# A change to a kernel

A Trainium2 kernel in raw Bass. Each change is traced through the code before it is run; then its result is given, and at the end why.

## The inputs

From the reference program:

~~~python
kernel_name = 'mk_sandwich_d1_jaxref_r8_e8cfbd'
_drawn_inputs = setup_inputs
def setup_inputs(seed: int=0):
    np.random.seed(seed)
    _w = jnp.asarray
    def _L0_attn_setup():
        import jax, jax.numpy as jnp
        import numpy as np
        NUM_HEADS = 16
        key = jax.random.key(seed)
        ks = jax.random.split(key, 11)
        B, S, D = (4, 128, 128)
        M = 128
        hd = D // NUM_HEADS
        s = 0.02
        return {'x': jax.random.normal(ks[0], (B, S, D), jnp.float32), 'Wq': jax.random.normal(ks[1], (D, D), jnp.float32) * s, 'bq': jax.random.normal(ks[2], (D,), jnp.float32) * s, 'Wk': jax.random.normal(ks[3], (D, D), jnp.float32) * s, 'bk': jax.random.normal(ks[4], (D,), jnp.float32) * s, 'Wv': jax.random.normal(ks[5], (D, D), jnp.float32) * s, 'bv': jax.random.normal(ks[6], (D,), jnp.float32) * s, 'Wo': jax.random.normal(ks[7], (D, D), jnp.float32) * s, 'bo': jax.random.normal(ks[8], (D,), jnp.float32) * s, 'rel_k': jax.random.normal(ks[9], (2 * M + 1, hd), jnp.float32), 'rel_v': jax.random.normal(ks[10], (2 * M + 1, hd), jnp.float32)}
    _L0_attn_in = _L0_attn_setup()
    def _L0_ffn_setup():
        import jax, jax.numpy as jnp
        import numpy as np
        E = 16
        H = 128
        F = 256
        TOP_K = 1
        B, S = (2, 128)
        key = jax.random.key(seed)
        ks = jax.random.split(key, 7)
        s = 0.02
        return {'hidden_states': jax.random.normal(ks[0], (B, S, H), jnp.float32), 'w_router': jax.random.normal(ks[1], (E, H), jnp.float32) * s, 'gate_up_proj': jax.random.normal(ks[2], (E, H, 2 * F), jnp.float32) * s, 'down_proj': jax.random.normal(ks[3], (E, F, H), jnp.float32) * s, 'w_gate': jax.random.normal(ks[4], (F, H), jnp.float32) * s, 'w_up': jax.random.normal(ks[5], (F, H), jnp.float32) * s, 'w_down': jax.random.normal(ks[6], (H, F), jnp.float32) * s}
    _L0_ffn_in = _L0_ffn_setup()
    _d = {'L0_attn_x': _L0_attn_in['x'], 'L0_attn_Wq': _L0_attn_in['Wq'], 'L0_attn_bq': _L0_attn_in['bq'], 'L0_attn_Wk': _L0_attn_in['Wk'], 'L0_attn_bk': _L0_attn_in['bk'], 'L0_attn_Wv': _L0_attn_in['Wv'], 'L0_attn_bv': _L0_attn_in['bv'], 'L0_attn_Wo': _L0_attn_in['Wo'], 'L0_attn_bo': _L0_attn_in['bo'], 'L0_attn_rel_k': _L0_attn_in['rel_k'], 'L0_attn_rel_v': _L0_attn_in['rel_v'], 'L0_ffn_w_router': _L0_ffn_in['w_router'], 'L0_ffn_gate_up_proj': _L0_ffn_in['gate_up_proj'], 'L0_ffn_down_proj': _L0_ffn_in['down_proj'], 'L0_ffn_w_gate': _L0_ffn_in['w_gate'], 'L0_ffn_w_up': _L0_ffn_in['w_up'], 'L0_ffn_w_down': _L0_ffn_in['w_down']}
    _x0 = _d['L0_attn_x']
    _d['L0_attn_x'] = jax.random.normal(jax.random.fold_in(jax.random.key(seed), 1), (16, 512, 128), dtype=_x0.dtype)
    del _x0
    return _d
def setup_inputs(seed=0):
    import zlib
    import numpy as np
    out = dict(_drawn_inputs(seed))
    spreads = {}
    factors = {'L0_attn_bq': 3.688, 'L0_attn_Wk': 4.338, 'L0_attn_bk': 8.0}
    for name, (base, spread) in spreads.items():
        noise = np.random.default_rng([zlib.crc32(name.encode()), seed]).standard_normal(out[name].shape)
        drawn = base * np.exp(spread * noise) if base else spread * noise
        out[name] = jnp.asarray(drawn.astype(out[name].dtype))
    for name, factor in factors.items():
        out[name] = (out[name] * factor).astype(out[name].dtype)
    return out
~~~

## The kernel

This version passes the check below. Parts that the changes do not touch are left out, as marked.

~~~python
# ... lines 1 to 4 stand in the diff
F32 = mybir.dt.float32
F16 = mybir.dt.float16
I32 = mybir.dt.int32
U32 = mybir.dt.uint32
ACT = mybir.ActivationFunctionType
ALU = mybir.AluOpType
AX = mybir.AxisListType
B, S, D = 16, 512, 128
H, HD = 16, 8
M = 128
NP = B // 2
P = 128
NT = S // P
E, F = 16, 256
TOK = B * S
TILES = TOK // P
UNITS = 2 * NP
SORTED = TILES + E
EPS = 1e-5
NU, NS, NB = 4, 4, 8
TERMS = ((0, 0), (0, 1), (1, 0))
ROWS_TERM = 3 * HD
ROWS_HEAD = ROWS_TERM + 2
ROWS_REL = NU * ROWS_TERM
ROWS_CON = 4 * ROWS_HEAD
NE8 = 8
SLOTS = 2 * NT * NT * NS
# ... lines 32 to 38 left out
NEAR_BLOCKS = ((0, 2), (0, 3), (1, 4), (2, 4))
NEAR_OUT = (2 * P, P, 0, 0)
Z_W, Z_0 = 384, 255
def attention(nc, out, x, Wq, bq, Wk, bk, Wv, bv, Wo, bo, rel_k, rel_v, w_router, gate_up, down, w_gate, w_up, w_down):
    ctx = ExitStack()
    outer = ExitStack()
    def dram(name, shape, dt):
        return nc.dram_tensor(name, shape, dt, kind="Internal").ap()
# ... lines 47 to 54 left out
    xs_d = dram("xs_d", [SORTED * P, ROW], F32)
    ysh_d = dram("ysh_d", [SORTED * P, D], F32)
    x2T_d = dram("x2T_d", [UNITS, P, S], F32)
    with outer:
        def osb(name, shape, dt):
            return outer.enter_context(nc.sbuf_tensor(name, shape, dt))
        ident = osb("ident", [P, P], F32)
        sgu = osb("sgu", [P, 2 * F], F32)
        sdn = osb("sdn", [P, 2, D], F32)
        ones = osb("ones", [P, P], F32)
        iota_e = osb("iota_e", [P, E], F32)
        owner = osb("owner", [P, E], F32)
        WE = osb("WE", [P, E, 2 * F + 2 * D], F32)
        c15 = osb("c15", [P, NT], F32)
# ... lines 69 to 76 stand in the diff
    if k == 1:
        return eng.tensor_scalar(root[:].bitcast(I32), half[:].bitcast(I32), 1, None, ALU.logical_shift_right)
    return eng.tensor_scalar(root[:].bitcast(I32), root[:].bitcast(I32), -1.0, float(0x5F3759DF - (1 << 22)), ALU.mult, ALU.add)
def newton_step(eng, k, root, half, tmp, c15):
    if k % 4 == 0:
        return eng.tensor_tensor(tmp[:], root[:], root[:], ALU.mult)
    if k % 4 == 1:
        return eng.tensor_tensor(tmp[:], tmp[:], half[:], ALU.mult)
    if k % 4 == 2:
        return eng.tensor_tensor(tmp[:], c15[:], tmp[:], ALU.subtract)
    return eng.tensor_tensor(root[:], root[:], tmp[:], ALU.mult)
def attention_phase(nc, ctx, a):
    (x, Wq, bq, Wk, bk, Wv, bv, Wo, bo, rel_k, rel_v, w_router, w_gate, w_up, w_down) = (
        a[n] for n in "x Wq bq Wk bk Wv bv Wo bo rel_k rel_v w_router w_gate w_up w_down".split())
# ... lines 91 to 103 stand in the diff
    kb = sb("kb", [P, 3])
    vb = sb("vb", [P, 3, P])
    bo_s = sb("bo_s", [P, P])
# ... lines 107 to 118 stand in the diff
    we32 = WE[:].rearrange("p e n -> p (e n)")
    we16 = we32.bitcast(F16)
    n16 = NE8 * H * 32
    Qb = [we16[:, n16 * r:n16 * (r + 1)].rearrange("p (e h q) -> p e h q", e=NE8, h=H) for r in range(2)]
# ... lines 123 to 151 left out
    var2 = sb("var2", [P, NT])
    rstd2 = sb("rstd2", [P, NT])
    rtmp2 = sb("rtmp2", [P, NT])
# ... lines 155 to 182 left out
    unit_act = [w_flat[r][:, 4 * S:6 * S].rearrange("p (c n) -> p c n", c=2) for r in range(2)]
    unit_h = [w_flat[1][:, 2 * S * r:2 * S * (r + 1)].rearrange("p (c n) -> p c n", c=2) for r in range(2)]
    unit_y = [w_flat[r % 2][:, S * (6 + r // 2):S * (7 + r // 2)].rearrange("p (t d) -> p t d", t=NT) for r in range(4)]
    sc = [pb(f"sc{r}", [P, S]) for r in range(2)]
# ... lines 187 to 192 stand in the diff
             "qc_ld0 qc_ld1 kc_ld0 kc_ld1 kc_ld2 kc_ld3 s_done exp_done pv_done pv_ev rel_ev o_st "
             "o_ld o_step O_rdy op_ps ln_step x1_done xn2_done x2T_ps x2T_ev lg_ps lg_read lg_ev "
             "dve_passed pool_passed sp_passed root root2 top_step sg_done number_step sg_step xs_done oh_rdy cnt_ps cnt_read al_step spot_rdy z_st "
             "x2T_st unit_ld0 unit_ld1 unit_ld2 unit_ld3 unit_gu unit_silu unit_hid unit_dn unit_out unit_st0 unit_st1 unit_st2 unit_st3")
    s = {n: sem(n) for n in names.split()}
# ... lines 198 to 202 left out
    unit_st = [s[f"unit_st{r}"] for r in range(4)]
    def at_least(eng, name, value):
        if not (isinstance(value, int) and value <= 0):
            eng.wait_ge(s[name] if isinstance(name, str) else name, value)
# ... lines 207 to 212 left out
        for half in range(2):
            if slot - 64 * half in PREPARE_PE:
                shared.append(("prepare", half, PREPARE_PE[slot - 64 * half]))
        for half in range(2):
# ... lines 217 to 267 left out
    block = ctx.enter_context(nc.Block(no_gpsimd_drain=True))
    @block.sync
    def _(sp):
# ... lines 271 to 532 left out
        for u in range(4, 11):
            load_unit(u)
        store_x2T(NP - 1, 1)
# ... lines 536 to 541 stand in the diff
            k = in_.shape[0]
            return nc.tensor.transpose(out_, in_, ident[0:k, 0:k])
        def prep(n, b2, step, mix):
            c = 2 * n + b2
            if step == 0:
                pe.wait_ge(s["xn_done"], c + 1)
                for t in range(NT):
                    mm = transpose(mix[:, P * t:P * t + P], xn[:, t, :])
                mm.then_inc(s["xT_ps"], 1)
# ... lines 551 to 555 left out
            else:
                for t in range(NT):
                    mm = nc.tensor.matmul(mix[:, P * t:P * t + P], xnT[:, P * t:P * t + P], wvT[:], start=True, stop=True)
                mm.then_inc(s["v_ps"], 1)
# ... lines 560 to 564 left out
        for n in range(4):
            mm = transpose(sc[0][:, P * n:P * n + P], wraw[n])
        for n in range(4):
            mm = transpose(sc[1][:, P * n:P * n + P], gu_raw[n])
        for n in range(2):
            mm = transpose(mix[1][:, P * n:P * n + P], gu_raw[4 + n])
        mm = transpose(mix[1][:, 2 * P:2 * P + E], wr_raw)
# ... lines 572 to 686 left out
        for step in (1, 2, 3):
# ... lines 688 to 704 left out
        def gates_and_ups(u):
            pe.wait_ge(unit_ld[u % 4], 16 * (u // 4 + 1))
            for c in range(2):
                if u == 0:
                    pe.wait_ge(s["exp_done"], SLOTS * NP)
                    pe.wait_ge(s["pv_ev"], 2 * NT * NP)
                at_least(pe, "unit_hid", 2 * u + c - 1)
                nc.tensor.matmul(sc[c][:], sgu[:, P * c:P * c + P], unit_x[u % 4], start=True, stop=True)
                nc.tensor.matmul(pv[c][:], sgu[:, F + P * c:F + P * c + P], unit_x[u % 4], start=True, stop=True).then_inc(s["unit_gu"], 1)
        def downs(u):
            pe.wait_ge(s["unit_hid"], 2 * u + 2)
            if u == 0:
                pe.wait_ge(s["rel_ev"], 2 * NT * NP)
            at_least(pe, "unit_out", u - 1)
            for t in range(NT):
                for c in range(2):
                    mm = nc.tensor.matmul(rel[u % 2][:, P * t:P * t + P], unit_h[u % 2][:, c, P * t:P * t + P], sdn[:, c, :],
                                          start=(c == 0), stop=(c == 1), skip_group_check=True)
            mm.then_inc(s["unit_dn"], 1)
# ... lines 724 to 728 left out
        pe.wait_ge(s["cnt_read"], 2 * NP - 1)
# ... lines 730 to 733 left out
        finish(NP - 1, 1, 1, mix[0])
        downs(6)
        finish(NP - 1, 1, 2, mix[0])
# ... lines 737 to 746 stand in the diff
            c = 2 * n + b2
            if step == 0:
                act.wait_ge(s["xT_ps"], c + 1)
                at_least(act, "v_ps", c)
                nc.scalar.copy(xnT[:], mix[:]).then_inc(s["xnT_rdy"], 1)
# ... lines 752 to 772 left out
        for dst, src in ((wqT, sc[0][:, 0:P]), (wkT, sc[0][:, P:2 * P]), (wvT, sc[0][:, 2 * P:3 * P]), (woT, sc[0][:, 3 * P:4 * P]),
                         (sgu, sc[1][:]), (sdn, mix[1][:, 0:2 * P]), (wrT, mix[1][:, 2 * P:2 * P + E])):
# ... lines 775 to 792 left out
                at_least(act, "pv_done", SLOTS * i + 8 * (tile - 1))
# ... lines 794 to 799 left out
        def finish(n, b2, step, mix):
            c = 2 * n + b2
            if step == 0:
                act.wait_ge(s["x2T_ps"], c + 1)
                at_least(act, "lg_ps", c)
                at_least(act, "x2T_st", 16 * c)
                nc.scalar.copy(x2T[:], mix[:]).then_inc(s["x2T_ev"], 1)
            else:
                act.wait_ge(s["lg_ev"], c + 1)
                nc.scalar.activation(sg[:], lmax[:], ACT.Exp, scale=-1.0).then_inc(s["sg_done"], 1)
# ... lines 810 to 834 left out
        for step in range(1, 7):
            prep(0, 0, step, mix[0])
        by_head(0, 0, 0, range(H))
        for step in range(2):
            prep(0, 1, step, pv[0])
        by_head(0, 0, 1, range(H))
        for step in range(2, 7):
            prep(0, 1, step, pv[0])
        for half in range(2):
            by_head(0, 1, half, range(H))
        for step in range(7):
# ... lines 846 to 850 left out
        def silu(u):
            for c in range(2):
                act.wait_ge(s["unit_gu"], 2 * u + c + 1)
                at_least(act, "unit_hid", 2 * u + c - 3)
                nc.scalar.activation(unit_act[u % 2][:, c, :], sc[c][:], ACT.Silu).then_inc(s["unit_silu"], 1)
        def copy_y(u):
            act.wait_ge(s["unit_dn"], u + 1)
            at_least(act, unit_st[u % 4], 16 * NT * (u // 4))
            nc.scalar.copy(unit_y[u % 4].rearrange("p t d -> p (t d)"), rel[u % 2][:]).then_inc(s["unit_out"], 1)
# ... lines 860 to 866 left out
        finish(NP - 1, 1, 1, mix[0])
        copy_y(7)
        silu(8)
# ... lines 870 to 876 stand in the diff
        def link(ins):
            count[0] += 1
            ins.then_inc(s["dve_set"], 1)
            dve.wait_ge(s["dve_set"], count[0])
# ... lines 881 to 885 left out
        def moments(src, stats, mean_var, half, rs, base, step, part):
            if part == 0:
                for t in range(NT):
                    ins = nc.vector.bn_stats(stats[:, t, :], src[:, t, :])
                ins.then_inc(s[step], 1)
                return
            dve.wait_ge(s[step], base + 1)
            dve.sem_inc(s["dve_passed"], 1)
            for t in range(NT):
                ins = nc.vector.bn_aggr(mean_var[:, t, :], stats[:, t, :])
            ins.then_inc(s[step], 1)
# ... lines 897 to 899 left out
        def normalize(dst, src, mean_var, rs, root, roots):
            dve.wait_ge(s[root], NEWTON_STEPS * (roots + 1))
            for t in range(NT):
                ins = nc.vector.tensor_scalar(dst[:, t, :], src[:, t, :], mean_var[:, t, 0:1], rs[:, t:t + 1], ALU.subtract, ALU.mult)
            return ins
        def prep(n, b2, step, mix=None):
# ... lines 906 to 922 left out
        for step in range(3):
# ... lines 924 to 1057 left out
            def link(k, ins):
                ins.then_inc(s["al_step"], 1)
# ... lines 1060 to 1067 left out
                vec.tensor_copy(counted[:].rearrange("p a t e -> p (a t e)"), mix[:, 0:2 * NT * E]).then_inc(s["cnt_read"], 1)
# ... lines 1069 to 1152 left out
        for step in range(2):
# ... lines 1154 to 1165 left out
        for half in range(2):
            outputs(NP - 1, NT - 1, half)
        def hidden(u):
            for c in range(2):
                dve.wait_ge(s["unit_silu"], 2 * u + c + 1)
                at_least(dve, "unit_dn", u - 1)
                nc.vector.tensor_tensor(unit_h[u % 2][:, c, :], unit_act[u % 2][:, c, :], pv[c][:], ALU.mult).then_inc(s["unit_hid"], 1)
        last = NP - 1
        hidden_at = {14: 0, PLACE_STEPS: 1}
        for since, part in place_at[0]:
            if since >= SLOTS - FINISH[0]:
                place_tokens(last, 0, part, bank("finish", 0, 3))
                if part in hidden_at:
                    hidden(hidden_at[part])
        for u, steps in ((3, range(0, 6)), (4, range(6, 9)), (5, range(9, 13)), (7, range(13, 16))):
            for earlier in range({3: 2, 4: 4, 5: 5, 7: 6}[u], u + 1):
# ... lines 1182 to 1194 stand in the diff
        pool.memset(ident[:], 0.0).then_inc(ps_, 1)
        pool.memset(ones[:], 1.0).then_inc(ps_, 1)
        pool.wait_ge(ps_, 2)
        pool.affine_select(out=ident[:], in_=ident[:], compare_op=ALU.not_equal, fill=1.0, base=0,
                           pattern=[[-1, P]], channel_multiplier=1).then_inc(ps_, 1)
        pool.affine_select(out=tri, in_=ones[:], compare_op=ALU.is_gt, fill=0.0, base=0,
                           pattern=[[1, P]], channel_multiplier=-1).then_inc(ps_, 1)
        pool.tensor_copy(ones16[:], ones[:]).then_inc(ps_, 1)
        pool.affine_select(out=hmask[:], in_=ones[:, 0:H], compare_op=ALU.is_ge, fill=0.0, base=0,
                           pattern=[[-HD, H]], channel_multiplier=1).then_inc(ps_, 1)
        pool.wait_ge(ps_, 6)
        pool.tensor_copy(tri16[:], tri).then_inc(ps_, 1)
        pool.iota(tau_i[:], [[0, 1]], base=0, channel_multiplier=P).then_inc(ps_, 1)
        pool.affine_select(out=hmask[:], in_=hmask[:], compare_op=ALU.is_ge, fill=0.0, base=HD - 1,
                           pattern=[[HD, H]], channel_multiplier=-1).then_inc(ps_, 1)
        pool.iota(number_i[:], [[S, 2], [P, NT // 2]], base=1, channel_multiplier=1).then_inc(ps_, 1)
# ... lines 1211 to 1251 left out
        def split(n, b2):
            split_high(n, b2)
            split_rest(n, b2)
        def refine(root, ve, tmp, name, n):
            for k in range(NEWTON_STEPS):
                newton_step(pool, k, root, ve, tmp, c15).then_inc(s[name], 1)
                pool.wait_ge(s[name], NEWTON_STEPS * n + k + 1)
# ... lines 1259 to 1262 left out
        def root2(n, half, k):
            c = 2 * n + half
            pool.wait_ge(s["ln_step"], 12 * c + 6 * (k + 1))
            refine(rstd2, var2, rtmp2, "root2", 2 * c + k)
# ... lines 1267 to 1293 left out
        def zeros(buf, value=0.0):
            flat = buf[:].rearrange({5: "p a b c d -> p (a b c d)", 4: "p a b c -> p (a b c)", 3: "p a b -> p (a b)", 2: "p a -> p a"}[len(buf.shape)])
# ... lines 1296 to 1305 left out
        for n in range(3):
            pool.partition_all_reduce(bmax[:, n:n + 1], bnd[:, n:n + 1], P, bass.bass_isa.ReduceOp.max).then_inc(ps_, 1)
        pool.memset(vst[:, :, :, :, HD:HD + 1].rearrange("p a b c o -> p (a b) (c o)"), 1.0).then_inc(z, 1)
        for e in range(E):
            pool.memset(iota_e[:, e:e + 1], float(e - E)).then_inc(z, 1)
# ... lines 1311 to 1319 left out
        def scatter_unit(u):
            pool.wait_ge(s["unit_out"], u + 1)
            pool.wait_ge(s["z_st"], 2 * ZERO_STORES)
# ... lines 1323 to 1341 stand in the diff
BOUNDS_MAX = 13
SCALED = BOUNDS + 7
RPART_READY = SCALED + 7
# ... lines 1345 to 1347 left out
NEWTON_STEPS = 12
PLACE_STEPS = 27
# ... lines 1350 to 1363 left out
BY_HEAD = (1, 10, 6, 14)
OUTPUTS_AT = (5, 8)
FINISH = (85, 24)
# ... lines 1367 to 1639 stand in the diff
_OUTS = [((16, 512, 128), "float32")]
def kernel(**inputs):
    import numpy as _np
# ... lines 1643 to 1652 left out
    for i, (shape, dtype) in enumerate(_OUTS):
# ... lines 1654 to 1659 left out
~~~

## The check

Each version is built for the chip and then run in the instruction-level simulator with its race detector on. The run must end, and the outputs must be finite and agree with the reference within bounds. A version can fail by a data race, a semaphore race, a deadlock, NaN or inf, wrong values, a read of memory that it has not written, or a refusal by the build. The simulator fills memory that was never written with NaN and refuses most reads of bytes that still belong to an earlier tile. The race detector takes semaphore waits and drains, with what follows from them, as order. Queue order serves between TensorE's matmuls and transposes, except in the row-tile case below; on another engine it does not order a compute instruction's write after an earlier compute instruction's read, whatever the distance. It also counts as data races, when nothing orders them, two engines on one PSUM bank and 32-partition quadrant, reads included; two matmuls from different row tiles of one tiling mode into one bank and quadrant; and two Pool instructions in which different Q7 cores both read or both write the same 16 partitions, the cores being counted from each operand's start partition. A wait on an engine's compute instruction covers its earlier compute instructions. Most reads of SBUF or PSUM bytes last written under another tensor's name are refused, padding included.

## Change 1, to the kernel above

~~~diff
--- before.py
+++ after.py
@@ -1,4 +1,5 @@
 from contextlib import ExitStack
+import math
 import concourse.bass as bass
 import numpy as np
 from concourse import mybir
@@ -69,8 +70,6 @@
         moe_sem = {n: outer.enter_context(nc.semaphore(n)) for n in MOE_SEMS.split()}
         with ctx:
             attention_phase(nc, ctx, locals())
-        with ExitStack() as moe_ctx:
-            expert_phase(nc, moe_ctx, locals())
 def root_guess_step(eng, k, mean_var, half, root):
     if k == 0:
         return eng.tensor_scalar(half[:], mean_var[:, :, 1], EPS, 0.5, ALU.add, ALU.mult)
@@ -91,13 +90,19 @@
     (qt_d, qm_d, qn_d, kt_d, vs_d, rvp_d, opv_d, orl_d, xs_d, ysh_d, x2T_d) = (
         a[n] for n in "qt_d qm_d qn_d kt_d vs_d rvp_d opv_d orl_d xs_d ysh_d x2T_d".split())
     ident, sgu, sdn, ones, iota_e, owner, WE, c15 = (a[n] for n in "ident sgu sdn ones iota_e owner WE c15".split())
-    gate_up, down, we_ld, scat = a["gate_up"], a["down"], a["moe_sem"]["we_ld"], a["moe_sem"]["scat"]
+    gate_up, down, out, we_ld, scat = a["gate_up"], a["down"], a["out"], a["moe_sem"]["we_ld"], a["moe_sem"]["scat"]
     def sb(name, shape, dt=F32):
         return ctx.enter_context(nc.sbuf_tensor(name, shape, dt))
     def pb(name, shape, dt=F32):
         return ctx.enter_context(nc.psum_tensor(name, shape, dt))
     def sem(name):
         return ctx.enter_context(nc.semaphore(name))
+    def part_of_shared(start, *shape):
+        n = math.prod(shape)
+        assert start + n <= shared_part.shape[1]
+        names = "abc"[:len(shape)]
+        flat = shared_part[:, start:start + n]
+        return flat if len(shape) == 1 else flat.rearrange(f"p ({' '.join(names)}) -> p {' '.join(names)}", **dict(zip(names[1:], shape[1:])))
     wqT, wkT, wvT, woT = (sb(n, [P, P]) for n in ("wqT", "wkT", "wvT", "woT"))
     wrT = sb("wrT", [P, E])
     bq_s = sb("bq_s", [P, 1])
@@ -107,12 +112,14 @@
     escale = sb("escale", [P, 1])
     Wt = sb("Wt", [ROWS_REL, WT_W + 1], F16)
     Wn = sb("Wn", [P, WN_W + 1], F16)
-    Rv = sb("Rv", [P, Z_W, HD])
     hmask = sb("hmask", [P, H])
-    KC = [sb(f"KC{j}", [ROWS_CON, 2, 4, 2, P], F16) for j in range(NT)]
-    VC = [sb(f"VC{j}", [P, 2, 2, H, 9]) for j in range(NT)]
-    QC = [sb(f"QC{r}", [ROWS_CON, 2, 4, 4, P], F16) for r in range(2)]
-    QT = [sb(f"QT{r}", [ROWS_REL, 2, H, P], F16) for r in range(2)]
+    shared_part = sb("shared_part", [P, 4 * 1024 + 2 * 2048 + 2 * 2048 + 4 * 576 + Z_W * HD])
+    part16 = shared_part[:].bitcast(F16)
+    KC = [part16[0:ROWS_CON, 2048 * j:2048 * j + 2048].rearrange("p (b g v k) -> p b g v k", b=2, g=4, v=2) for j in range(NT)]
+    QC = [part16[0:ROWS_CON, 8192 + 4096 * r:12288 + 4096 * r].rearrange("p (b g h q) -> p b g h q", b=2, g=4, h=4) for r in range(2)]
+    QT = [part16[0:ROWS_REL, 16384 + 4096 * r:20480 + 4096 * r].rearrange("p (b h q) -> p b h q", b=2, h=H) for r in range(2)]
+    VC = [shared_part[:, 12288 + 576 * j:12864 + 576 * j].rearrange("p (b v h n) -> p b v h n", b=2, v=2, h=H) for j in range(NT)]
+    Rv = shared_part[:, 14592:14592 + Z_W * HD].rearrange("p (z d) -> p z d", d=HD)
     w = [sb(f"w{r}", [P, NU, 2, H, 32]) for r in range(2)]
     pv_s = sb("pv_s", [P, 2, 4, P])
     rel_s = sb("rel_s", [P, NU, 2 * H, NB])
@@ -187,6 +194,32 @@
     mix = [pb(f"mix{r}", [P, S]) for r in range(2)]
     pv = [pb(f"pv{r}", [P, S]) for r in range(2)]
     rel = [pb(f"rel{r}", [P, S]) for r in range(2)]
+    we = [part_of_shared(768 * r, 2 * F + 2 * D) for r in range(RING)]
+    srow = [part_of_shared(5376 + 1024 * r, GROUP, D) for r in range(2)]
+    x1g = [part_of_shared(7424 + 1032 * r, GROUP, D + 1) for r in range(2)]
+    ysh = [part_of_shared(9488 + 1024 * r, GROUP, D) for r in range(2)]
+    yg = [part_of_shared(11536 + 1024 * r, GROUP, D) for r in range(2)]
+    og = [part_of_shared(13584 + 1024 * r, GROUP, D) for r in range(2)]
+    hT = [part_of_shared(15632 + 256 * r, 2, P) for r in range(4)]
+    act_s = [part_of_shared(16656 + 256 * r, 2, P) for r in range(2)]
+    sT = [part_of_shared(17168 + 128 * r, P) for r in range(2)]
+    eid_p = sb("eid_p", [P, 1])
+    eid_e = sb("eid_e", [P, E])
+    diag = sb("diag", [P, P])
+    eid = sb("eid", [1, SORTED], I32)
+    pad_i = sb("pad_i", [P, GROUP], I32)
+    pad = sb("pad", [P, GROUP])
+    st3 = [sb(f"st3{r}", [P, GROUP, 6]) for r in range(2)]
+    mv3 = [sb(f"mv3{r}", [P, GROUP, 2]) for r in range(2)]
+    var3, rstd3 = ([sb(f"{n}{r}", [P, GROUP]) for r in range(2)] for n in ("var3_", "rstd3_"))
+    rtmp3 = sb("rtmp3", [P, GROUP])
+    oidx_f = [sb(f"oidx_f{r}", [P, GROUP]) for r in range(2)]
+    oidx = [sb(f"oidx{r}", [P, GROUP], U32) for r in range(2)]
+    gu = [sc[r][:].rearrange("p (c n) -> p c n", c=4) for r in range(2)]
+    tr = [mix[r][:, 0:P] for r in range(2)]
+    y_p = [pv[0][:, 0:D], pv[1][:, 0:D], rel[0][:, 0:D], rel[1][:, 0:D]]
+    m = a["moe_sem"]
+    xs_ld, x1_ld, ysh_ld, out_st = ([m[f"{n}{r}"] for r in range(2)] for n in ("xs_ld", "x1_ld", "ysh_ld", "out_st"))
     names = ("w_ld w_ld2 tab pool_set dve_set act_set pe_set sp_set wt_ld rv_ld zeroed kc_zeroed "
              "x_ld0 x_ld1 xn_step xn_done xT_ps xnT_rdy q_ps q_ev k_ps k_read k_ev v_ps v_ev qsplit ksplit "
              "qs_st qn_st qm_step qm_rdy qm_st ks_st vs_st qb_done qn_ld0 qn_ld1 nat_ps mx_done ms_step ms_done ms_st "
@@ -536,6 +569,34 @@
         for u in range(11, UNITS):
             load_unit(u)
         sp.wait_ge(s["z_st"], 2 * ZERO_STORES)
+        def expert_rows(src, g, c0, c1):
+            return src[P * GROUP * g:P * GROUP * (g + 1), c0:c1].rearrange("(k p) n -> p k n", p=P)
+        def load_rows(g):
+            at_least(sp, m["sT_ps"], GROUP * (g - 1))
+            sp.dma_start(srow[g % 2], expert_rows(xs_d, g, 0, D)).then_inc(xs_ld[g % 2], 16)
+        def load_ysh(g):
+            at_least(sp, m["y_ev"], GROUP * (g - 1))
+            sp.dma_start(ysh[g % 2], expert_rows(ysh_d, g, 0, D)).then_inc(ysh_ld[g % 2], 16)
+        def load_x1(g):
+            at_least(sp, m["out_rdy"], 2 * (g - 1))
+            sp.dma_start(x1g[g % 2], expert_rows(xs_d, g, D, ROW)).then_inc(x1_ld[g % 2], 16)
+        sp.wait_ge(s["s_done"], SLOTS * NP)
+        sp.wait_ge(s["pv_done"], SLOTS * NP)
+        sp.wait_ge(scat, 64 * 2 * NP)
+        for g in range(2):
+            load_rows(g)
+        for r in range(4):
+            sp.wait_ge(unit_st[r], 16 * NT * (UNITS // 4))
+        for g in range(2):
+            load_ysh(g)
+        for g in range(2):
+            load_x1(g)
+        for g in range(2, GROUPS):
+            load_rows(g)
+            load_ysh(g)
+            if g > 2:
+                load_x1(g - 1)
+        load_x1(GROUPS - 1)
     @block.tensor
     def _(pe):
         def transpose(out_, in_):
@@ -737,10 +798,49 @@
         downs(7)
         finish(NP - 1, 1, 3, mix[0])
         gates_and_ups(8)
-        for u in range(9, UNITS):
+        for u in range(9, UNITS - 1):
             gates_and_ups(u)
             downs(u - 1)
+        pe.wait_ge(s["cnt_read"], 2 * NP)
+        pe.wait_ge(m["cnt_step"], 3)
+        nc.tensor.matmul(mix[1][:, 0:P], ones[:], diag[:], start=True, stop=True).then_inc(m["cnt_ps2"], 1)
+        gates_and_ups(UNITS - 1)
+        downs(UNITS - 2)
         downs(UNITS - 1)
+        def transpose_rows(n):
+            g, k = n // GROUP, n % GROUP
+            if k == 0:
+                pe.wait_ge(xs_ld[g % 2], 16 * (g // 2 + 1))
+            if n == 0:
+                pe.wait_ge(m["eid_rdy"], 1)
+            at_least(pe, m["sT_ev"], n - 1)
+            nc.tensor.transpose(tr[n % 2], srow[g % 2][:, k, :], ident[:]).then_inc(m["sT_ps"], 1)
+        def expert_gates(n):
+            pe.wait_ge(m["sT_ev"], n + 1)
+            pe.wait_ge(m["we_done"], n + 1)
+            if n == 0:
+                pe.wait_ge(s["unit_hid"], 2 * UNITS)
+            at_least(pe, m["h_done"], n - 1)
+            for c in range(4):
+                mm = nc.tensor.matmul(gu[n % 2][:, c, :], we[n % RING][:, P * c:P * c + P], sT[n % 2], start=True, stop=True)
+            mm.then_inc(m["gu_ps"], 1)
+        def expert_downs(n):
+            pe.wait_ge(m["h_done"], n + 1)
+            if n == 2:
+                pe.wait_ge(s["unit_out"], UNITS)
+            at_least(pe, m["y_ev"], n - 3)
+            for c in range(2):
+                mm = nc.tensor.matmul(y_p[n % 4], hT[n % 4][:, c, :], we[n % RING][:, 2 * F + D * c:2 * F + D * c + D], start=(c == 0), stop=(c == 1))
+            mm.then_inc(m["y_ps"], 1)
+        transpose_rows(0)
+        for n in range(SORTED):
+            if n < SORTED - 1:
+                transpose_rows(n + 1)
+            expert_gates(n)
+            if n >= 2:
+                expert_downs(n - 2)
+        for n in (SORTED - 2, SORTED - 1):
+            expert_downs(n)
     @block.scalar
     def _(act):
         def prep(n, b2, step, mix):
@@ -870,7 +970,30 @@
         for u in range(9, UNITS):
             silu(u)
             copy_y(u - 1)
+        def expert_weights(n):
+            at_least(act, m["y_ps"], n - RING + 1)
+            e = act.value_load(eid[0:1, n:n + 1], min_val=0, max_val=E - 1)
+            nc.scalar.copy(we[n % RING], WE[:, bass.ds(e, 1), :].rearrange("p o n -> p (o n)")).then_inc(m["we_done"], 1)
+        def copy_rows(n):
+            act.wait_ge(m["sT_ps"], n + 1)
+            at_least(act, m["gu_ps"], n - 1)
+            nc.scalar.copy(sT[n % 2], tr[n % 2]).then_inc(m["sT_ev"], 1)
+        def expert_silu(n):
+            act.wait_ge(m["gu_ps"], n + 1)
+            at_least(act, m["h_done"], n - 1)
+            nc.scalar.activation(act_s[n % 2], gu[n % 2][:, 0:2, :], ACT.Silu).then_inc(m["silu_done"], 1)
+        act.wait_ge(m["we_ld"], 48)
+        act.wait_ge(m["eid_rdy"], 1)
+        for n in range(AHEAD):
+            expert_weights(n)
         copy_y(UNITS - 1)
+        copy_rows(0)
+        for n in range(SORTED):
+            if n < SORTED - 1:
+                copy_rows(n + 1)
+            expert_silu(n)
+            if n + AHEAD < SORTED:
+                expert_weights(n + AHEAD)
     @block.vector
     def _(dve):
         count = [0]
@@ -1182,13 +1305,122 @@
                 hidden(earlier)
             for step in steps:
                 finish(last, 1, step, mix[0])
+            if u in (4, 5):
+                base = NEWTON_STEPS * (2 * (2 * last + 1) + u - 4)
+                dve.wait_ge(s["ln_step"], 12 * (2 * last + 1) + 6 * (u - 3))
+                for k in range(NEWTON_STEPS):
+                    dve.wait_ge(s["root2"], base + k)
+                    newton_step(nc.vector, k, rstd2, var2, rtmp2, c15).then_inc(s["root2"], 1)
         place_tokens(last, 1, 0, mix[0])
         finish(last, 1, 16, mix[0])
+        def expert_ids():
+            dve.wait_ge(s["al_step"], PLACE_STEPS * (2 * NP))
+            nc.vector.scalar_tensor_tensor(out=eid_e[:], in0=iota_e[:], scalar=float(E), in1=owner[:], op0=ALU.add, op1=ALU.mult).then_inc(m["cnt_step"], 1)
+            dve.wait_ge(m["cnt_step"], 1)
+            nc.vector.tensor_reduce(eid_p[:], eid_e[:], AX.X, ALU.add).then_inc(m["cnt_step"], 1)
+            dve.wait_ge(m["cnt_step"], 2)
+            nc.vector.tensor_scalar(diag[:], ident[:], eid_p[:, 0:1], None, ALU.mult).then_inc(m["cnt_step"], 1)
+            dve.wait_ge(m["iotas"], 1)
+            nc.vector.tensor_copy(pad[:], pad_i[:]).then_inc(m["cnt_step"], 1)
+            dve.wait_ge(m["cnt_step"], 4)
+            dve.wait_ge(m["cnt_ps2"], 1)
+            nc.vector.tensor_copy(eid[:], mix[1][0:1, 0:SORTED]).then_inc(m["eid_rdy"], 1)
         for u in range(8, UNITS):
             hidden(u)
             for part in range(1, PLACE_STEPS + 1):
                 if (part - 1) // 9 == u - 8:
                     place_tokens(last, 1, part, None)
+            if u == 11:
+                expert_ids()
+        def expert_hidden(n):
+            dve.wait_ge(m["silu_done"], n + 1)
+            at_least(dve, m["y_ps"], n - 3)
+            nc.vector.tensor_tensor(hT[n % 4], act_s[n % 2], gu[n % 2][:, 2:4, :], ALU.mult).then_inc(m["h_done"], 1)
+        def add_shared(n):
+            g, k = n // GROUP, n % GROUP
+            if k == 0:
+                dve.wait_ge(ysh_ld[g % 2], 16 * (g // 2 + 1))
+                at_least(dve, m["fin_step"], 4 * (g - 2) + 1)
+            dve.wait_ge(m["y_ps"], n + 1)
+            nc.vector.tensor_tensor(yg[g % 2][:, k, :], y_p[n % 4], ysh[g % 2][:, k, :], ALU.add).then_inc(m["y_ev"], 1)
+        def expert_moments(n):
+            g, k = n // GROUP, n % GROUP
+            dve.wait_ge(m["y_ev"], n + 1)
+            nc.vector.bn_stats(st3[g % 2][:, k, :], yg[g % 2][:, k, :]).then_inc(m["st_step"], 1)
+        def mean_and_variance(n):
+            g, k = n // GROUP, n % GROUP
+            dve.wait_ge(m["st_step"], n + 1)
+            nc.vector.bn_aggr(mv3[g % 2][:, k, :], st3[g % 2][:, k, :]).then_inc(m["mv_step"], 1)
+        def refine(f, k):
+            g, k0, size = ENDINGS[f]
+            tiles = slice(k0, k0 + size)
+            half, root, tmp = var3[g % 2][:, tiles], rstd3[g % 2][:, tiles], rtmp3[:, tiles]
+            if k == 0:
+                dve.wait_ge(m["mv_step"], GROUP * g + k0 + size)
+                ins = nc.vector.tensor_scalar(half, mv3[g % 2][:, tiles, 1], EPS, 0.5, ALU.add, ALU.mult)
+            else:
+                dve.wait_ge(m["root3"], REFINE_STEPS * f + k)
+                if k == 1:
+                    ins = nc.vector.tensor_scalar(root.bitcast(I32), half.bitcast(I32), 1, None, ALU.logical_shift_right)
+                elif k == 2:
+                    ins = nc.vector.tensor_scalar(root.bitcast(I32), root.bitcast(I32), -1.0, float(0x5F3759DF - (1 << 22) - (1 << 31)), ALU.mult, ALU.add)
+                elif k % 3 == 0:
+                    ins = nc.vector.tensor_tensor(tmp, root, root, ALU.mult)
+                elif k % 3 == 1:
+                    ins = nc.vector.tensor_tensor(tmp, tmp, half, ALU.mult)
+                else:
+                    ins = nc.vector.scalar_tensor_tensor(out=root, in0=tmp, scalar=1.5, in1=root, op0=ALU.subtract, op1=ALU.mult)
+            ins.then_inc(m["root3"], 1)
+        def places(g):
+            num = x1g[g % 2][:, :, D]
+            dve.wait_ge(x1_ld[g % 2], 16 * (g // 2 + 1))
+            at_least(dve, out_st[g % 2], 16 * GROUP * (g // 2))
+            nc.vector.scalar_tensor_tensor(out=oidx_f[g % 2][:], in0=num, scalar=0.0, in1=pad[:], op0=ALU.is_equal, op1=ALU.mult).then_inc(m["oidx_step"], 1)
+            dve.wait_ge(m["oidx_step"], 2 * g + 1)
+            nc.vector.scalar_tensor_tensor(out=oidx_f[g % 2][:], in0=num, scalar=1.0, in1=oidx_f[g % 2][:], op0=ALU.subtract, op1=ALU.max).then_inc(m["oidx_step"], 1)
+            dve.wait_ge(m["oidx_step"], 2 * g + 2)
+            nc.vector.tensor_copy(oidx[g % 2][:], oidx_f[g % 2][:]).then_inc(m["oidx_rdy"], 1)
+        def expert_normalize(f, quarter):
+            g, k0, size = ENDINGS[f]
+            if quarter == 0:
+                dve.wait_ge(m["root3"], REFINE_STEPS * (f + 1))
+                if k0 == 0:
+                    at_least(dve, out_st[g % 2], 16 * GROUP * (g // 2))
+            for k in range(k0 + size // 4 * quarter, k0 + size // 4 * (quarter + 1)):
+                ins = nc.vector.tensor_scalar(og[g % 2][:, k, :], yg[g % 2][:, k, :], mv3[g % 2][:, k, 0:1], rstd3[g % 2][:, k:k + 1], ALU.subtract, ALU.mult)
+            ins.then_inc(m["fin_step"], 1)
+        def residual(f, half):
+            g, k0, size = ENDINGS[f]
+            dve.wait_ge(m["fin_step"], 4 * f + 2 * half + 2)
+            tiles = slice(k0 + size // 2 * half, k0 + size // 2 * (half + 1))
+            nc.vector.tensor_tensor(og[g % 2][:, tiles, :], og[g % 2][:, tiles, :], x1g[g % 2][:, tiles, 0:D], ALU.add).then_inc(m["out_rdy"], 1)
+        def ending(f, step, third):
+            g, k0, size = ENDINGS[f]
+            since = step - (GROUP * g + k0 + size + 5)
+            if 0 <= since < REFINE_STEPS // 3:
+                refine(f, 3 * since + third)
+            since -= REFINE_STEPS // 3
+            if third == 2:
+                if since == -1 and k0 == 0:
+                    places(g)
+                if since == 2:
+                    residual(f, 0)
+                if since == 4:
+                    residual(f, 1)
+                if 0 <= since < 4:
+                    expert_normalize(f, since)
+        for n in range(SORTED + 5 + REFINE_STEPS // 3 + 5):
+            for third in range(3):
+                for f in range(len(ENDINGS)):
+                    ending(f, n, third)
+                if third == 0 and n < SORTED:
+                    expert_hidden(n)
+                if third == 1 and 0 <= n - 3 < SORTED:
+                    add_shared(n - 3)
+            if 0 <= n - 5 < SORTED:
+                mean_and_variance(n - 5)
+            if 0 <= n - 4 < SORTED:
+                expert_moments(n - 4)
     @block.gpsimd
     def _(pool):
         ps_ = s["pool_set"]
@@ -1323,19 +1555,28 @@
             for t in range(NT):
                 pool.indirect_dma_start(ysh_d, bass.IndirectOffsetOnAxis(ap=spots[:, NT * u + t:NT * u + t + 1], axis=0),
                                         unit_y[u % 4][:, t, :], None).then_inc(unit_st[u % 4], 16)
-        for u in range(3):
-            scatter_unit(u)
-        root2(NP - 1, 1, 0)
-        scatter_unit(3)
-        root2(NP - 1, 1, 1)
-        for u in range(4, 11):
+        pool.iota(pad_i[:], [[P, GROUP]], base=NOWHERE, channel_multiplier=1).then_inc(m["iotas"], 1)
+        for u in range(11):
             scatter_unit(u)
         scatter(NP - 1, 1)
         for u in range(11, UNITS):
             scatter_unit(u)
+        def store_rows(f):
+            g, k0, size = ENDINGS[f]
+            if k0 == 0:
+                pool.wait_ge(m["oidx_rdy"], g + 1)
+            for k in range(size):
+                if k % (size // 2) == 0:
+                    pool.wait_ge(m["out_rdy"], 2 * f + 2 * k // size + 1)
+                pool.indirect_dma_start(out.rearrange("b s d -> (b s) d"), bass.IndirectOffsetOnAxis(ap=oidx[g % 2][:, k0 + k:k0 + k + 1], axis=0),
+                                        og[g % 2][:, k0 + k, :], None, bounds_check=TOK - 1, oob_is_err=False).then_inc(out_st[g % 2], 16)
+        for f in range(len(ENDINGS)):
+            store_rows(f)
         pool.wait_ge(scat, 64 * 2 * NP)
         for r in range(4):
             pool.wait_ge(unit_st[r], 16 * NT * (UNITS // 4))
+        for r in range(2):
+            pool.wait_ge(out_st[r], 16 * GROUP * (GROUPS // 2))
 IDENT_READY = 3
 EARLY = 8 + 4
 BOUNDS = EARLY + 8
@@ -1367,273 +1608,15 @@
 LOAD_O = (79, 16)
 MOE_SEMS = ("scat we_ld cnt_ps2 cnt_step eid_rdy iotas xs_ld0 xs_ld1 x1_ld0 x1_ld1 ysh_ld0 ysh_ld1 sT_ps sT_ev we_done gu_ps silu_done "
             "h_done y_ps y_ev st_step mv_step dve_passed2 pool_passed2 fin_step root3 oidx_step oidx_rdy out_rdy out_st0 out_st1")
-RING = 8
+RING = 7
 GROUP = 8
 GROUPS = SORTED // GROUP
 ROW = 2 * D + 1
 HALF = D
 NOWHERE = 1 << 20
-def expert_phase(nc, ctx, a):
-    s = a["moe_sem"]
-    xs_d, ysh_d, out = a["xs_d"], a["ysh_d"], a["out"]
-    ident, ones, iota_e, owner, WE, c15 = (a[n] for n in "ident ones iota_e owner WE c15".split())
-    def sb(name, shape, dt=F32):
-        return ctx.enter_context(nc.sbuf_tensor(name, shape, dt))
-    def pb(name, shape, dt=F32):
-        return ctx.enter_context(nc.psum_tensor(name, shape, dt))
-    eid_p = sb("eid_p", [P, 1])
-    eid_e = sb("eid_e", [P, E])
-    diag = sb("diag", [P, P])
-    eid = sb("eid", [1, SORTED], I32)
-    pad_i = sb("pad_i", [P, GROUP], I32)
-    pad = sb("pad", [P, GROUP])
-    srow = [sb(f"srow{r}", [P, GROUP, D]) for r in range(2)]
-    x1g = [sb(f"x1g{r}", [P, GROUP, D + 1]) for r in range(2)]
-    ysh = [sb(f"ysh{r}", [P, GROUP, D]) for r in range(2)]
-    sT = [sb(f"sT{r}", [P, P]) for r in range(2)]
-    we = [sb(f"we{r}", [P, 2 * F + 2 * D]) for r in range(RING)]
-    act_s = [sb(f"act_s{r}", [P, 2, P]) for r in range(2)]
-    hT = [sb(f"hT{r}", [P, 2, P]) for r in range(4)]
-    yg = [sb(f"yg{r}", [P, GROUP, D]) for r in range(2)]
-    st3 = [sb(f"st3{r}", [P, GROUP, 6]) for r in range(2)]
-    mv3 = [sb(f"mv3{r}", [P, GROUP, 2]) for r in range(2)]
-    var3, rstd3 = ([sb(f"{n}{r}", [P, GROUP]) for r in range(2)] for n in ("var3_", "rstd3_"))
-    rtmp3 = sb("rtmp3", [P, GROUP])
-    c15g = sb("c15g", [P, GROUP])
-    og = [sb(f"og{r}", [P, GROUP, D]) for r in range(2)]
-    oidx_f = [sb(f"oidx_f{r}", [P, GROUP]) for r in range(2)]
-    oidx = [sb(f"oidx{r}", [P, GROUP], U32) for r in range(2)]
-    gu = [pb(f"gu{r}", [P, 4, P]) for r in range(2)]
-    tr = [pb(f"tr{r}", [P, P]) for r in range(2)]
-    y_p = [pb(f"y_p{r}", [P, D]) for r in range(4)]
-    def ring(name, n):
-        return [s[f"{name}{r}"] for r in range(n)]
-    xs_ld, x1_ld, ysh_ld, out_st = ring("xs_ld", 2), ring("x1_ld", 2), ring("ysh_ld", 2), ring("out_st", 2)
-    def at_least(eng, semaphore, value):
-        if not (isinstance(value, int) and value <= 0):
-            eng.wait_ge(semaphore, value)
-    def loop(eng, body):
-        for i in range(GROUPS // 2):
-            body(i, i == 0, i == GROUPS // 2 - 1)
-    def times(g, r, per_group):
-        return per_group * (g // 2) if isinstance(g, int) else per_group // 2 * (g - r)
-    block = ctx.enter_context(nc.Block(no_gpsimd_drain=True))
-    @block.sync
-    def _(sp):
-        def rows(src, g, c0, c1):
-            return src[bass.ds(g * GROUP * P, GROUP * P), c0:c1].rearrange("(k p) n -> p k n", p=P)
-        def load_rows(g, r):
-            at_least(sp, s["sT_ps"], GROUP * (g - 1))
-            sp.dma_start(srow[r][:], rows(xs_d, g, 0, D)).then_inc(xs_ld[r], 16)
-        def load_ysh(g, r):
-            at_least(sp, s["y_ev"], GROUP * (g - 1))
-            sp.dma_start(ysh[r][:], rows(ysh_d, g, 0, D)).then_inc(ysh_ld[r], 16)
-        def load_x1(g, r):
-            at_least(sp, s["out_rdy"], 2 * (g - 1))
-            sp.dma_start(x1g[r][:], rows(xs_d, g, D, ROW)).then_inc(x1_ld[r], 16)
-        load_rows(0, 0)
-        load_ysh(0, 0)
-        def groups(i, first, last):
-            for r in range(2):
-                if not (last and r == 1):
-                    load_rows(2 * i + r + 1, 1 - r)
-                load_x1(2 * i + r, r)
-                if not (last and r == 1):
-                    load_ysh(2 * i + r + 1, 1 - r)
-        loop(sp, groups)
-    @block.gpsimd
-    def _(pool):
-        pool.iota(pad_i[:], [[P, GROUP]], base=NOWHERE, channel_multiplier=1).then_inc(s["iotas"], 1)
-        pool.memset(c15g[:], 1.5).then_inc(s["iotas"], 1)
-        def store(g, r):
-            pool.wait_ge(s["oidx_rdy"], g + 1)
-            pool.sem_inc(s["pool_passed2"], 1)
-            for k in range(GROUP):
-                if k % (GROUP // 2) == 0:
-                    pool.wait_ge(s["out_rdy"], 2 * g + 2 * k // GROUP + 1)
-                    pool.sem_inc(s["pool_passed2"], 1)
-                pool.indirect_dma_start(out.rearrange("b s d -> (b s) d"), bass.IndirectOffsetOnAxis(ap=oidx[r][:, k:k + 1], axis=0),
-                                        og[r][:, k, :], None, bounds_check=TOK - 1, oob_is_err=False).then_inc(out_st[r], 16)
-        def groups(i, first, last):
-            for r in range(2):
-                store(2 * i + r, r)
-        loop(pool, groups)
-        for r in range(2):
-            pool.wait_ge(out_st[r], 16 * GROUP * (GROUPS // 2))
-    @block.tensor
-    def _(pe):
-        pe.wait_ge(s["cnt_step"], 3)
-        nc.tensor.matmul(gu[0][:, 0, :], ones[:], diag[:], start=True, stop=True).then_inc(s["cnt_ps2"], 1)
-        pe.wait_ge(s["eid_rdy"], 1)
-        def transpose_rows(n, m, i):
-            k, r = m % GROUP, m // GROUP
-            if k == 0:
-                pe.wait_ge(xs_ld[r], 16 * (i + 1))
-            at_least(pe, s["sT_ev"], n - 1)
-            nc.tensor.transpose(tr[k % 2][:], srow[r][:, k, :], ident[:]).then_inc(s["sT_ps"], 1)
-        def gates_and_ups(n, m):
-            pe.wait_ge(s["sT_ev"], n + 1)
-            pe.wait_ge(s["we_done"], n + 1)
-            at_least(pe, s["h_done"], n - 1)
-            for c in range(4):
-                mm = nc.tensor.matmul(gu[m % 2][:, c, :], we[m % RING][:, P * c:P * c + P], sT[m % 2][:], start=True, stop=True)
-            mm.then_inc(s["gu_ps"], 1)
-        def downs(n, m):
-            pe.wait_ge(s["h_done"], n + 1)
-            at_least(pe, s["y_ev"], n - 3)
-            for c in range(2):
-                mm = nc.tensor.matmul(y_p[m % 4][:], hT[m % 4][:, c, :], we[m % RING][:, 2 * F + D * c:2 * F + D * c + D], start=(c == 0), stop=(c == 1))
-            mm.then_inc(s["y_ps"], 1)
-        transpose_rows(0, 0, 0)
-        def groups(i, first, last):
-            for m in range(2 * GROUP):
-                n = 2 * GROUP * i + m
-                if m < 2 * GROUP - 1:
-                    transpose_rows(n + 1, m + 1, i)
-                elif not last:
-                    transpose_rows(n + 1, 0, i + 1)
-                gates_and_ups(n, m)
-                if not (first and m < 2):
-                    downs(n - 2, m - 2)
-        loop(pe, groups)
-        for n in (SORTED - 2, SORTED - 1):
-            downs(n, n)
-    @block.scalar
-    def _(act):
-        act.wait_ge(s["we_ld"], 48)
-        act.wait_ge(s["eid_rdy"], 1)
-        def weights(n, m):
-            at_least(act, s["y_ps"], n - RING + 1)
-            e = act.value_load(eid[0:1, bass.ds(n, 1)], min_val=0, max_val=E - 1)
-            nc.scalar.copy(we[m % RING][:], WE[:, bass.ds(e, 1), :].rearrange("p o n -> p (o n)")).then_inc(s["we_done"], 1)
-        def copy_rows(n, m):
-            act.wait_ge(s["sT_ps"], n + 1)
-            at_least(act, s["gu_ps"], n - 1)
-            nc.scalar.copy(sT[m % 2][:], tr[m % 2][:]).then_inc(s["sT_ev"], 1)
-        def silu(n, m):
-            act.wait_ge(s["gu_ps"], n + 1)
-            at_least(act, s["h_done"], n - 1)
-            nc.scalar.activation(act_s[m % 2][:], gu[m % 2][:, 0:2, :], ACT.Silu).then_inc(s["silu_done"], 1)
-        for n in range(AHEAD):
-            weights(n, n)
-        copy_rows(0, 0)
-        def groups(i, first, last):
-            for m in range(2 * GROUP):
-                n = 2 * GROUP * i + m
-                if not (last and m == 2 * GROUP - 1):
-                    copy_rows(n + 1, m + 1)
-                silu(n, m)
-                if not (last and m + AHEAD >= 2 * GROUP):
-                    weights(n + AHEAD, m + AHEAD)
-        loop(act, groups)
-    @block.vector
-    def _(dve):
-        count = [0]
-        def link(ins):
-            count[0] += 1
-            ins.then_inc(s["cnt_step"], 1)
-            dve.wait_ge(s["cnt_step"], count[0])
-        link(nc.vector.scalar_tensor_tensor(out=eid_e[:], in0=iota_e[:], scalar=float(E), in1=owner[:], op0=ALU.add, op1=ALU.mult))
-        link(nc.vector.tensor_reduce(eid_p[:], eid_e[:], AX.X, ALU.add))
-        link(nc.vector.tensor_scalar(diag[:], ident[:], eid_p[:, 0:1], None, ALU.mult))
-        dve.wait_ge(s["iotas"], 2)
-        link(nc.vector.tensor_copy(pad[:], pad_i[:]))
-        dve.wait_ge(s["cnt_ps2"], 1)
-        nc.vector.tensor_copy(eid[:], gu[0][0:1, 0, 0:SORTED]).then_inc(s["eid_rdy"], 1)
-        def hidden(n, m):
-            dve.wait_ge(s["silu_done"], n + 1)
-            at_least(dve, s["y_ps"], n - 3)
-            nc.vector.tensor_tensor(hT[m % 4][:], act_s[m % 2][:], gu[m % 2][:, 2:4, :], ALU.mult).then_inc(s["h_done"], 1)
-        def add_shared(n, m, i):
-            k, r = m % GROUP, m // GROUP
-            if k == 0:
-                dve.wait_ge(ysh_ld[r], 16 * (i + 1))
-                at_least(dve, s["fin_step"], 4 * (2 * i + r - 2) + 1)
-            dve.wait_ge(s["y_ps"], n + 1)
-            nc.vector.tensor_tensor(yg[r][:, k, :], y_p[m % 4][:], ysh[r][:, k, :], ALU.add).then_inc(s["y_ev"], 1)
-        def moments(n, m):
-            k, r = m % GROUP, m // GROUP
-            dve.wait_ge(s["y_ev"], n + 1)
-            nc.vector.bn_stats(st3[r][:, k, :], yg[r][:, k, :]).then_inc(s["st_step"], 1)
-        def mean_and_variance(n, m):
-            k, r = m % GROUP, m // GROUP
-            dve.wait_ge(s["st_step"], n + 1)
-            dve.sem_inc(s["dve_passed2"], 1)
-            nc.vector.bn_aggr(mv3[r][:, k, :], st3[r][:, k, :]).then_inc(s["mv_step"], 1)
-        def refine(g, r, k):
-            if k == 0:
-                dve.wait_ge(s["mv_step"], GROUP * (g + 1))
-            else:
-                dve.wait_ge(s["root3"], REFINE_STEPS * g + k)
-            if k < 3:
-                ins = root_guess_step(nc.vector, k, mv3[r], var3[r], rstd3[r])
-            else:
-                ins = newton_step(nc.vector, k - 3, rstd3[r], var3[r], rtmp3, c15g)
-            ins.then_inc(s["root3"], 1)
-        def places(g, r):
-            num = x1g[r][:, :, D]
-            dve.wait_ge(x1_ld[r], times(g, r, 16) + 16)
-            at_least(dve, out_st[r], times(g, r, 16 * GROUP))
-            nc.vector.scalar_tensor_tensor(out=oidx_f[r][:], in0=num, scalar=0.0, in1=pad[:], op0=ALU.is_equal, op1=ALU.mult).then_inc(s["oidx_step"], 1)
-            dve.wait_ge(s["oidx_step"], 2 * g + 1)
-            nc.vector.scalar_tensor_tensor(out=oidx_f[r][:], in0=num, scalar=1.0, in1=oidx_f[r][:], op0=ALU.subtract, op1=ALU.max).then_inc(s["oidx_step"], 1)
-            dve.wait_ge(s["oidx_step"], 2 * g + 2)
-            nc.vector.tensor_copy(oidx[r][:], oidx_f[r][:]).then_inc(s["oidx_rdy"], 1)
-        def normalize(g, r, quarter):
-            if quarter == 0:
-                dve.wait_ge(s["root3"], REFINE_STEPS * (g + 1))
-                at_least(dve, out_st[r], times(g, r, 16 * GROUP))
-            for k in range(GROUP // 4 * quarter, GROUP // 4 * (quarter + 1)):
-                ins = nc.vector.tensor_scalar(og[r][:, k, :], yg[r][:, k, :], mv3[r][:, k, 0:1], rstd3[r][:, k:k + 1], ALU.subtract, ALU.mult)
-            ins.then_inc(s["fin_step"], 1)
-        def residual(g, r, half):
-            dve.wait_ge(s["fin_step"], 4 * g + 2 * half + 2)
-            tiles = slice(GROUP // 2 * half, GROUP // 2 * (half + 1))
-            nc.vector.tensor_tensor(og[r][:, tiles, :], og[r][:, tiles, :], x1g[r][:, tiles, 0:D], ALU.add).then_inc(s["out_rdy"], 1)
-        def finish(since, g, r):
-            if since == REFINED - 1:
-                places(g, r)
-            if since == REFINED + 2:
-                residual(g, r, 0)
-            if since == REFINED + 4:
-                residual(g, r, 1)
-            if REFINED <= since < REFINED + 4:
-                normalize(g, r, since - REFINED)
-        def refine_now(since, g, r, third):
-            if GROUP + 5 <= since < REFINED:
-                refine(g, r, 3 * (since - GROUP - 5) + third)
-        def groups(i, first, last):
-            for m in range(2 * GROUP):
-                n = 2 * GROUP * i + m
-                live = [(m % GROUP + GROUP * ago, 2 * i + m // GROUP - ago, (m // GROUP - ago) % 2) for ago in (0, 1, 2)
-                        if not (first and m // GROUP < ago)]
-                for since, g, r in live:
-                    refine_now(since, g, r, 0)
-                hidden(n, m)
-                for since, g, r in live:
-                    refine_now(since, g, r, 1)
-                if not (first and m < 3):
-                    add_shared(n - 3, (m - 3) % (2 * GROUP), i if m >= 3 else i - 1)
-                for since, g, r in live:
-                    refine_now(since, g, r, 2)
-                    finish(since, g, r)
-                if not (first and m < 5):
-                    mean_and_variance(n - 5, (m - 5) % (2 * GROUP))
-                if not (first and m < 4):
-                    moments(n - 4, (m - 4) % (2 * GROUP))
-        loop(dve, groups)
-        for step in range(2 * GROUP, 4 * GROUP):
-            for q in range(2):
-                since, g = step - GROUP * q, GROUPS - 2 + q
-                for third in range(3):
-                    refine_now(since, g, q, third)
-                finish(since, g, q)
-            for ago, do in ((3, lambda n, m: add_shared(n, m, GROUPS // 2 - 1)), (5, mean_and_variance), (4, moments)):
-                if step - ago < 2 * GROUP:
-                    do(SORTED - 2 * GROUP + step - ago, step - ago)
 AHEAD = 4
-REFINE_STEPS = 3 + NEWTON_STEPS
-REFINED = GROUP + 5 + REFINE_STEPS // 3
+REFINE_STEPS = 3 + 9
+ENDINGS = [(g, 0, GROUP) for g in range(GROUPS - 1)] + [(GROUPS - 1, 0, GROUP // 2), (GROUPS - 1, GROUP // 2, GROUP // 2)]
 _INS = ["L0_attn_x", "L0_attn_Wq", "L0_attn_bq", "L0_attn_Wk", "L0_attn_bk", "L0_attn_Wv", "L0_attn_bv", "L0_attn_Wo", "L0_attn_bo",
         "L0_attn_rel_k", "L0_attn_rel_v", "L0_ffn_w_router", "L0_ffn_gate_up_proj", "L0_ffn_down_proj",
         "L0_ffn_w_gate", "L0_ffn_w_up", "L0_ffn_w_down"]
~~~

### Trace

1. Hunks in the diff's order.
 - `import math`, for the new `part_of_shared`.
 - `expert_phase` is no longer called, so the boundary between the two blocks disappears.
 - KC, QC, QT, VC and Rv become views of one `shared_part`.
 - Expert buffers (`we`, `srow`, `x1g`, `ysh`, `yg`, `og`, `hT`, `act_s`, `sT`) overlay it. Small tiles are added, and `gu`, `tr`, `y_p` become views of sc, mix, pv and rel.
 - SP: expert loads appended.
 - PE: the count matmul goes in before the last unit's gates, then expert matmuls follow.
 - ACT: `expert_weights`, `copy_rows`, `expert_silu`.
 - DVE: the last two root2 refinements, `expert_ids` after `u == 11`, then the expert steps.
 - Pool: iota of `pad_i`, root2 calls removed, `store_rows` appended.
 - Constants: RING 8 to 7, REFINE_STEPS 12, ENDINGS; the old phase deleted.

2. Layout of `shared_part`. Its size is 4096 + 4096 + 4096 + 2304 + 3072 = 17664 words. KC holds fp16 0..8191, which is words 0..4095; QC holds words 4096..8191, QT 8192..12287, VC 12288..14591 and Rv 14592..17663. The overlays: `we` ends at 7*768 = 5376, `srow` at 7424, `x1g` at 7424 + 2*1032 = 9488 (8*129 = 1032), `ysh` at 11536, `yg` at 13584, `og` at 15632, `hT` at 16656, `act_s` at 17168 and `sT` at 17424. All of it fits under 17664 with no overlap among the expert buffers. The old tensors move without growing, and the added small tiles replace nothing large.

3. Do the overlays race with attention readers? SP writes `srow` over QC after `sp.wait_ge(s["s_done"], SLOTS * NP)` and the pv_done wait, which cover PE's score and value matmuls. ACT writes `we[0..3]` over KC after `eid_rdy`, which follows `cnt_ps2`, a PE instruction behind all attention matmuls. `sT` over Rv follows `sT_ps`, also late on PE. These overlays are ordered by those waits. Whether any other engine reads these views lies in omitted lines.

4. Root2 on DVE. For u = 4 the base is 12*(2*15+0) = 360, with ln_step 186; for u = 5 it is 372, with 192. Pool runs refinements n = 0..29, giving exactly 360 increments. Can Pool's last wait at 360 be met by a DVE increment? DVE's first step waits for 360 itself, so no. For k = 11 the DVE wait is 371 and the increment makes 372, the next base. The first normalize wait for half 1 is 12*31 = 372, reached after the u = 4 block. Which finish step contains normalize is left out; the split at steps 9 and 13 is consistent with it.

5. DVE program around `expert_ids`. UNITS is 2 * NP = 16. Hidden units 0 and 1 come from `hidden_at`; the u-list gives 2, 3, 4, 5, 6 and 7. Then `for u in range(8, UNITS)` runs hidden(8) with parts 1..9, hidden(9) with 10..18, hidden(10) with 19..27, then hidden(11), then `expert_ids()`. Each hidden adds 2 to `unit_hid`, so 24 increments have been issued on entry. All 27 placement parts are issued by then, so the `al_step` wait concerns earlier work only; the owner input is ready if those parts each increment it, which is in omitted lines.

6. Inside `expert_ids`, cnt_step goes 1, 2, 3, and the pad copy makes 4 after `iotas` 1. Pool issues that iota before any of its final `scatter_unit` calls, so it is not held by them. Next comes `dve.wait_ge(m["cnt_ps2"], 1)`, in DVE's stream ahead of hidden(12). What must PE finish to deliver it?

7. PE program: `for u in range(9, UNITS - 1)` is u = 9..14, each `gates_and_ups(u)` then `downs(u - 1)`. Only after that come the waits on cnt_read 16 and cnt_step 3 and the matmul with `.then_inc(m["cnt_ps2"], 1)`. By hand against `unit_hid` = 24:
 - u = 9: gates need 17 and 18; downs(8) needs 18. Passes.
 - u = 12: gates need 23 for c = 0 and 24 for c = 1; downs(11) needs 2*11 + 2 = 24. Passes.
 - u = 13: `at_least(pe, "unit_hid", 2 * u + c - 1)` with c = 0 needs 25. The 25th increment belongs to hidden(12), c = 0.
 
 PE stops at gates 13. Even beyond it, downs(12) needs 26 and downs(13) needs 28.

8. Could anything else raise `unit_hid` to 25 or raise `cnt_ps2`? The only printed increment of `unit_hid` is in `hidden`, on DVE, which is parked at the `cnt_ps2` wait. The only printed increment of `cnt_ps2` is the matmul behind PE's loop; the old one was deleted with `expert_phase`. Each stream executes its waits in program order. The cycle is DVE waits for cnt_ps2, PE waits for unit_hid 25, and DVE would supply it later. No timing escapes it: the count matmul would need to sit no later than downs(11) for `u == 11` to work.

9. Other engines at that point. ACT runs silu(12), since gates 12 were issued, then copy_y(11) and stalls at silu(13) waiting for unit_gu 27. Pool stalls at scatter_unit(12) for unit_out 13. SP's expert loads wait on unit stores that never finish. None of them can release PE or DVE.

10. Remaining places. Negative root seed: subtracting 1<<31 sets the sign, and `(tmp - 1.5) * root` flips it each of 9/3 = 3 iterations, ending positive. Ring of 7: weights n waits y_ps n - 6, that is downs(n - 7) complete, right for slot n % 7. `hT` of 4 waits y_ps n - 3, also right. Stores: endings 9 and 10 split group 9 by 4 + 4, and each parity gets 5 groups of 8 stores, matching the final `16 * GROUP * 5`. `mix[1]` for the count is free after cnt_read 16. PSUM views keep eight banks.

11. Weighing. The overlays and PSUM reuse close on the printed waits. The cycle between `cnt_ps2` on DVE and `unit_hid` 25 on PE is certain on every schedule and comes before any expert work. A race in omitted attention lines is only possible. The forecast is a run that stops with PE at gates 13 and DVE inside `expert_ids`.

Verdict before the run: it deadlocks (chance of passing: 3 in 100).

### Result

The version deadlocked.

~~~text
DeadlockException: Deadlock detected!
simulate(): machine quiescent with 22 timeline(s) still parked — deadlock:
  Core 0: PE waits for DVE, DVE waits for PE.
  Core 0: PE is stuck at I-24175 (Matmult, kernel.py:773): unit_hid (Sem220) is 24 and must be >= 25. DVE I-36118 (TensorTensor, kernel.py:1295) would add 1, but comes 2 instructions after I-36115, where DVE is stuck; 7 more instructions would add to it.
  Core 0: DVE is stuck at I-36115 (TensorCopy, kernel.py:1327): cnt_ps2 (Sem102) is 0 and must be >= 1. PE I-24209 (Matmult, kernel.py:806) would add 1, but comes 28 instructions after I-24175, where PE is stuck.
  Core 0: PL is stuck at I-39635 (EventSemaphore, just before kernel.py:1556): unit_out (Sem222) is 12 and must be >= 13. ACT I-28690 (TensorCopy, kernel.py:959) would add 1, but comes 5 instructions after I-28683, where ACT is stuck; 3 more instructions would add to it.
  Core 0: SP is stuck at I-2927 (EventSemaphore, just before kernel.py:579): unit_st0 (Sem223) is 192 and must be >= 256. PL I-39638 (DMACopy, kernel.
~~~

## Trying a fix

Steps 7 and 8 found this fault. PE is stuck at gates 13 with unit_hid 24 of 25, DVE at cnt_ps2 0 of 1; Pool's unit_out wait follows. A repair must supply 28 increments of unit_hid before expert_ids, so the call moves behind hidden(13); PE's order stays.

~~~diff
--- before.py
+++ after.py
@@ -1331,5 +1331,5 @@
                 if (part - 1) // 9 == u - 8:
                     place_tokens(last, 1, part, None)
-            if u == 11:
+            if u == 13:
                 expert_ids()
         def expert_hidden(n):
~~~

After hidden(13), unit_hid reaches 28. PE can then pass gates 13 and 14 and downs(12) and downs(13), whose largest need is 28, and run the count matmul. DVE continues to hidden(14), which releases gates 15. No count or space changes. The remaining risk is in the expert steps, never reached before: a race over shared_part with a left-out reader, or a slip in their waits. The printed waits and ring distances close, so a pass is likelier than not. Chance of passing: 77 in 100.

The patched version passed the check.

The run confirms that no cycle is left, in the simulator only, since the patched version was not run on a chip. The patch cures the fault and gives up the earlier start of `expert_ids`. "must supply 28 increments" holds for its `cnt_ps2` wait with PE's order kept; the arithmetic before it needs fewer. "never reached before" is false of `cnt_step` 1 to 4, Pool's `pad_i` iota and SP's first two row loads.

## Why change 1 failed

Each stream meets its waits in program order, so a signal may not stand behind a wait that only the signal's own waiter can later satisfy. That rule comes from the code.

Before the change the count matmul and its reader stood in `expert_phase`, after the whole unit loop, where no unit's `hidden(u)` call was still owed.

The Trainium skill's page on debugging hangs lists unsatisfiable semaphore waits as a cause, so a chip would hang too; not run.

The trace in hindsight. The forecast was right. Step 5 fixed DVE's position and step 7 decided the case with PE's need.

Step 9 is false in "SP's expert loads wait on unit stores": load_rows(0) and load_rows(1) stand before the `unit_st` waits, and their own thresholds are -8 and 0, so those waits do not hold them. The message shows SP already past them, at its `unit_st0` wait, so step 11's "before any expert work" is too broad as well. The cycle is unaffected.

Step 8's "no later than downs(11)" is slightly too narrow: directly behind downs(11), ahead of gates 13, the matmul would serve too.

Steps 3, 4 and 5 left points to omitted lines: other readers of the overlaid views, the normalize step and the owner input. The patched version's pass settles these for the simulator only.

To carry over. When a cross-engine handoff is inserted among other handshakes, as in a software-pipelined loop, count at the consumer's wait how many increments it has already issued, and compare that with the highest threshold the producer must pass before its signalling instruction.
